# Reordering the sync engine's row stores against the routing scatters and the slot loads in the attention + MoE kernel

A Trainium2 kernel in raw Bass, reviewed for correctness before it was run.

## The reference

~~~python
import numpy as np
import jax
import jax.numpy as jnp
def _softmax(x, axis=-1):
    return jax.nn.softmax(x, axis=axis)
def _gelu(x):
    return jax.nn.gelu(x, approximate=True)
def _silu(x):
    return jax.nn.silu(x)
def _sigmoid(x):
    return jax.nn.sigmoid(x)
def _layernorm(x, axis=-1, eps=1e-05):
    m = jnp.mean(x, axis=axis, keepdims=True)
    v = jnp.var(x, axis=axis, keepdims=True)
    return (x - m) / jnp.sqrt(v + eps)
def _scatter_add(tgt, idx, src, axis=0):
    return tgt.at[idx].add(src)
def _segment_sum(src, seg, n):
    return jax.ops.segment_sum(src, seg, n)
kernel_name = 'mk_xattn_ffn_d1_seqx_r4_0881f4'
def setup_inputs(seed: int=0):
    np.random.seed(seed)
    _w = jnp.asarray
    def _rec_inputs():
        import jax
        import jax.numpy as jnp
        _rk = jax.random.key(seed)
        x = 0.5 + 0.2887 * jax.random.normal(jax.random.fold_in(_rk, 1), (4, 512, 512), jnp.float32)
        _lenS = 512 - jax.random.randint(jax.random.fold_in(_rk, 7), (4,), 0, max(1, 512 // 4) + 1, jnp.int32)
        _lenS2 = 512 - jax.random.randint(jax.random.fold_in(_rk, 8), (4,), 0, max(1, 512 // 4) + 1, jnp.int32)
        _ctx_512P = jax.random.normal(jax.random.fold_in(_rk, 11), (4, 16, 128), jnp.float32)
        _ctx_512c = jax.random.dirichlet(jax.random.fold_in(_rk, 511), 0.3 * jnp.ones((16,), jnp.float32), (4, 512))
        _ctx_512t = jnp.einsum('bsk,bkd->bsd', _ctx_512c, _ctx_512P)
        _ctx_512t = _ctx_512t * jax.lax.rsqrt(jnp.mean(jnp.square(_ctx_512t)) + 1e-12) * 0.953939
        ctx_512 = -0.000392918 + 0.999932 * (_ctx_512t + 0.3 * jax.random.normal(jax.random.fold_in(_rk, 611), (4, 512, 128), jnp.float32))
        return (x, ctx_512)
    x, ctx_512 = _rec_inputs()
    def _L0_xattn_setup():
        import jax, jax.numpy as jnp
        import numpy as np
        B, N, D = (16, 512, 128)
        H = 4
        TOP_K_RATIO = 0.3
        key = jax.random.key(seed)
        k1, k2, k3, k4 = jax.random.split(key, 4)
        h = jax.random.normal(k1, (B, N, D), dtype=jnp.float32)
        adj_raw = jax.random.uniform(k2, (B, N, N), dtype=jnp.float32)
        lim = 1.0 / np.sqrt(D)
        Wq = jax.random.uniform(k3, (D, D), minval=-lim, maxval=lim, dtype=jnp.float32)
        Wk = jax.random.uniform(k4, (D, D), minval=-lim, maxval=lim, dtype=jnp.float32)
        gamma_raw = jnp.float32(-0.85)
        return {'h': h, 'adj_raw': adj_raw, 'Wq': Wq, 'Wk': Wk, 'gamma_raw': gamma_raw}
    _L0_xattn_all = _L0_xattn_setup()
    _L0_xattn_in = {k: v for k, v in _L0_xattn_all.items() if k in ('Wq', 'Wk', 'gamma_raw')}
    del _L0_xattn_all
    def _L0_ffn_setup():
        import jax, jax.numpy as jnp
        import numpy as np
        ALPHA = 1.702
        LIMIT = 7.0
        TOP_K = 4
        B, S, H = (1, 256, 512)
        E, D = (16, 512)
        key = jax.random.key(seed)
        ks = jax.random.split(key, 7)
        s = 0.02
        return {'hidden_states': jax.random.normal(ks[0], (B, S, H), dtype=jnp.float32), 'router_weight': jax.random.normal(ks[1], (E, H), dtype=jnp.float32) * s, 'router_bias': jax.random.normal(ks[2], (E,), dtype=jnp.float32) * s, 'gate_up_proj': jax.random.normal(ks[3], (E, H, 2 * D), dtype=jnp.float32) * s, 'gate_up_proj_bias': jax.random.normal(ks[4], (E, 2 * D), dtype=jnp.float32) * s, 'down_proj': jax.random.normal(ks[5], (E, D, H), dtype=jnp.float32) * s, 'down_proj_bias': jax.random.normal(ks[6], (E, H), dtype=jnp.float32) * s}
    _L0_ffn_all = _L0_ffn_setup()
    _L0_ffn_in = {k: v for k, v in _L0_ffn_all.items() if k in ('router_weight', 'router_bias', 'gate_up_proj', 'gate_up_proj_bias', 'down_proj', 'down_proj_bias')}
    del _L0_ffn_all
    return {'x': x, 'ctx_512': ctx_512, 'L0_xattn_Wq': _L0_xattn_in['Wq'], 'L0_xattn_Wk': _L0_xattn_in['Wk'], 'L0_xattn_gamma_raw': _L0_xattn_in['gamma_raw'], 'L0_ffn_router_weight': _L0_ffn_in['router_weight'], 'L0_ffn_router_bias': _L0_ffn_in['router_bias'], 'L0_ffn_gate_up_proj': _L0_ffn_in['gate_up_proj'], 'L0_ffn_gate_up_proj_bias': _L0_ffn_in['gate_up_proj_bias'], 'L0_ffn_down_proj': _L0_ffn_in['down_proj'], 'L0_ffn_down_proj_bias': _L0_ffn_in['down_proj_bias']}
def reference(x, ctx_512, L0_xattn_Wq, L0_xattn_Wk, L0_xattn_gamma_raw, L0_ffn_router_weight, L0_ffn_router_bias, L0_ffn_gate_up_proj, L0_ffn_gate_up_proj_bias, L0_ffn_down_proj, L0_ffn_down_proj_bias):
    import jax
    import jax.numpy as jnp
    def _L0_xattn_ref(h, adj_raw, Wq, Wk, gamma_raw):
        import jax, jax.numpy as jnp
        import numpy as np
        B, N, D = (16, 512, 128)
        H = 4
        TOP_K_RATIO = 0.3
        b, n, dm = h.shape
        d = dm // H
        Q = (h @ Wq.T).reshape(b, n, H, d).transpose(0, 2, 1, 3)
        K = (h @ Wk.T).reshape(b, n, H, d).transpose(0, 2, 1, 3)
        sim = jnp.einsum('bhnd,bhmd->bnm', Q, K) / (jnp.sqrt(jnp.float32(d)) * H)
        k = max(1, int(n * TOP_K_RATIO))
        topk_vals = jax.lax.top_k(sim, k)[0]
        threshold = topk_vals[:, :, -1:]
        sparse_mask = (sim >= threshold).astype(sim.dtype)
        A_learned = jax.nn.sigmoid(sim) * sparse_mask
        A_learned = (A_learned + jnp.swapaxes(A_learned, -1, -2)) * 0.5
        gamma = jax.nn.sigmoid(gamma_raw)
        return (1.0 - gamma) * adj_raw + gamma * A_learned
    def _L0_ffn_ref(hidden_states, router_weight, router_bias, gate_up_proj, gate_up_proj_bias, down_proj, down_proj_bias):
        import jax, jax.numpy as jnp
        import numpy as np
        ALPHA = 1.702
        LIMIT = 7.0
        TOP_K = 4
        B, S, H = (1, 256, 512)
        E, D = (16, 512)
        batch, seq, hdim = hidden_states.shape
        x = hidden_states.reshape(-1, hdim)
        T = x.shape[0]
        logits = x @ router_weight.T + router_bias
        top_val, top_idx = jax.lax.top_k(logits, TOP_K)
        top_val = jax.nn.softmax(top_val, axis=-1)
        router_scores = jnp.zeros_like(logits).at[jnp.arange(T)[:, None], top_idx].set(top_val)
        gate_up = jnp.einsum('th,ehd->etd', x, gate_up_proj) + gate_up_proj_bias[:, None, :]
        gate = gate_up[..., ::2]
        up = gate_up[..., 1::2]
        gate = jnp.minimum(gate, LIMIT)
        up = jnp.clip(up, -LIMIT, LIMIT)
        glu = gate * jax.nn.sigmoid(gate * ALPHA)
        out = jnp.einsum('etd,edh->eth', (up + 1.0) * glu, down_proj) + down_proj_bias[:, None, :]
        out = out * router_scores.T[:, :, None]
        out = out.sum(axis=0)
        return out.reshape(batch, seq, hdim)
    x = x + _L0_xattn_ref(ctx_512, _layernorm(x, axis=-1), L0_xattn_Wq, L0_xattn_Wk, L0_xattn_gamma_raw)
    x = x + _L0_ffn_ref(_layernorm(x, axis=-1), L0_ffn_router_weight, L0_ffn_router_bias, L0_ffn_gate_up_proj, L0_ffn_gate_up_proj_bias, L0_ffn_down_proj, L0_ffn_down_proj_bias)
    return x
_drawn_inputs = setup_inputs
def setup_inputs(seed=0):
    import zlib
    import numpy as np
    out = dict(_drawn_inputs(seed))
    spreads = {}
    factors = {'L0_ffn_router_bias': 6.067,
     'L0_ffn_gate_up_proj_bias': 8.0,
     'L0_ffn_down_proj_bias': 6.205}
    for name, (base, spread) in spreads.items():
        noise = np.random.default_rng([zlib.crc32(name.encode()), seed]).standard_normal(out[name].shape)
        drawn = base * np.exp(spread * noise) if base else spread * noise
        out[name] = jnp.asarray(drawn.astype(out[name].dtype))
    for name, factor in factors.items():
        out[name] = (out[name] * factor).astype(out[name].dtype)
    return out
~~~

## The kernel before

This version passed the check below.

Parts that the change does not touch are left out, as marked.

~~~python
import concourse.bass as bass
from concourse import mybir
from contextlib import ExitStack
P = 128
NB, N, H = 4, 512, 512
C = 128
HEADS = 4
E, TOP_K, D = 16, 4, 512
RT = N // P
NT = NB * RT
TOKENS = NB * N
HC = H // P
KEEP = max(1, int(N * 0.3))
SIM_SCALE = 1.0 / ((C // HEADS) ** 0.5 * HEADS)
ALPHA, LIMIT = 1.702, 7.0
EPS = 1e-5
NEG = -3.0e38
GAINS = (0.8, 0.7, 0.6, 0.5, 0.4, 0.3)
QUANTILE, DENSITY = 0.54, 0.345
AIM = KEEP - 4.5
BIG = 2.0 ** 100
UNROLL = 4
FROZEN = UNROLL
EARLY = NB - 1
TILES = -(-(TOKENS * TOP_K // P + E - 1 + FROZEN) // UNROLL) * UNROLL
SLOTS = E * TOKENS
GU = 2 * D
WIDE = GU + H
TABLE = TILES + 4
LAPS = TILES // UNROLL
SURE = TOKENS * TOP_K // P // UNROLL - 1
FIELDS = {"expert": (0, 4, E - 1), "buffer": (0, 1, 1), "early_0": (4, 1, 1), "early_1": (5, 1, 1),
# ... lines 33 to 35 left out
HALF = HC // 2
BD_ROWS = 64 + E
RAW = (32 * HALF + 16, 32 * HALF)
def xattn_moe_kernel(nc, x, ctx_in, wq, wk, gamma_raw, rw, rb, gup, gupb, dwn, dwnb, out):
    f32r = mybir.dt.float32r
    fp32, u32, i32 = mybir.dt.float32, mybir.dt.uint32, mybir.dt.int32
    ALU = mybir.AluOpType
    ACT = mybir.ActivationFunctionType
    AX = mybir.AxisListType
# ... lines 45 to 49 left out
    xn_d = nc.dram_tensor("xn_rows", [TOKENS + P, H], fp32, kind="Internal").ap()
    acc_d = nc.dram_tensor("acc_rows", [TOKENS + P, H], fp32, kind="Internal").ap()
    slot_d = nc.dram_tensor("slot_rows", [SLOTS + P, 2], u32, kind="Internal").ap()
    ctx = ExitStack()
    with ctx:
        def sb(name, shape, dt=fp32):
            return ctx.enter_context(nc.sbuf_tensor(name, shape, dt))
        def sem(name):
            return ctx.enter_context(nc.semaphore(name))
        banks = [ctx.enter_context(nc.psum_tensor(f"bank{i}", [P, 512], fp32)) for i in range(2)]
        bank67 = [ctx.enter_context(nc.psum_tensor(f"bank{i}", [P, 512], fp32)) for i in range(2, 4)]
        psG = [ctx.enter_context(nc.psum_tensor(f"gate_up_ps{i}", [P, GU], fp32)) for i in range(2)]
# ... lines 62 to 69 left out
        ps_ok = psG[1][:, 0:RT]
        ps_scT = [ps_t[0][0:BD_ROWS, :]] * EARLY + [bank67[1][0:BD_ROWS, :]]
        ps_bias = [[bank67[0][:], bank67[1][:], psG[1][:, 0:512], ps_m]] * EARLY + [
            [bank67[0][:], banks[1][:], bank67[1][:], ps_m]]
        ps_x, ps_h = banks
# ... lines 75 to 81 left out
        laps_tab = sb("laps_tab", [1, 1], i32)
        slot_i = sb("slot_i", [P, NT * TOP_K], u32)
        payload = sb("payload", [P, NT * TOP_K, 2], u32)
        at = -(-nc.sbuf_base // 64) * 64
        half_bytes = 2 * HC * WIDE * 4
# ... lines 87 to 101 left out
        xh, xl = tile_sb("xh", [P, 2, H], f32r), tile_sb("xl", [P, 2, H], f32r)
        gu_at = free[0]
        gu = tile_sb("gu", [P, GU])
        gc, uc = tile_sb("gc", [P, D]), tile_sb("uc", [P, D])
        sg, h1 = tile_sb("sg", [P, D]), tile_sb("h1", [P, D])
        hb = tile_sb("hb", [P, 2, D])
        hh_at = free[0]
        hh, hl = tile_sb("hh", [P, 2, D], f32r), tile_sb("hl", [P, 2, D], f32r)
        yb_at = free[0]
        yb = tile_sb("yb", [P, 2, H])
        x_sb = placed("x_sb", [P, NT, H], at + half_bytes)
        ctxT, qT, kT = tile_sb("ctxT", [P, N]), tile_sb("qT", [P, N]), tile_sb("kT", [P, N])
        wq_sb, wk_sb = tile_sb("wq_sb", [P, C]), tile_sb("wk_sb", [P, C])
        wqT, wkT = tile_sb("wqT", [P, C]), tile_sb("wkT", [P, C])
        rw_sb = tile_sb("rw_sb", [E, H])
        bd_raw = tile_sb("bd_raw", [BD_ROWS, H])
        junk = nc.alloc_sbuf_tensor_at("junk", [P, RT, N], mybir.dt.bfloat16, offset=free[0])
        ctx_sb = placed("ctx_sb", [P, NT, C], xg_at)
        A = placed("A", [P, RT, N], xh_at)
        sim = placed("sim", [P, 2, RT, N], gu_at)
        xn2T = placed("xn2T", [P, RT, N], hh_at)
        work = placed("work", [P, 2, N], yb_at)
        rwT = sb("rwT", [P, HC * E])
        rb_sb = sb("rb_sb", [P, E])
        bd_sb = sb("bd_sb", [BD_ROWS, H], f32r)
        lower = sb("lower", [P, P])
        ones = sb("ones", [P, P])
        iota_e = sb("iota_e", [P, E])
        slot0_e = sb("slot0_e", [P, E])
        fill = sb("fill", [P, E])
        short = sb("short", [P, 1])
        token_id = sb("token_id", [P, NT], i32)
        gam = sb("gam", [P, 4])
        eps_c = sb("eps_c", [P, 1])
        minus_big = sb("minus_big", [P, 1])
        iota8 = sb("iota8", [P, 8])
        top8 = sb("top8", [P, RT, 8])
        pick = sb("pick", [P, RT, 8])
        above = sb("above", [P, RT])
        okv = sb("okv", [P, RT])
        okf = sb("okf", [P, 1])
        oki = sb("oki", [P, 1], i32)
        guess = sb("guess", [P, RT])
        nguess = sb("nguess", [P, 2, RT])
        slope = sb("slope", [P, 2, RT])
        signs = sb("signs", [P, 2, RT])
        step_u = sb("step_u", [P, 2, RT])
        st1 = sb("st1", [P, 2, RT, 6])
        mv1 = sb("mv1", [P, 2, RT, 2])
        sd1 = sb("sd1", [P, 2, RT])
        thr = sb("thr", [P, RT])
        pads = (SLOTS + P) // P
        pad_i = A[:, 0, 0:pads].bitcast(i32)
        pad_rows = A[:].rearrange("p r n -> p (r n)")[:, N:N + 2 * pads].bitcast(i32).rearrange("p (a t) -> p a t", t=2)
        zero_rows = A[:, 3, :]
        x1 = sb("x1", [P, RT, N])
        xn2 = sb("xn2", [P, RT, N])
        st = sb("st", [P, RT, 6])
        mv = sb("mv", [P, RT, 2])
        sd = sb("sd", [P, RT])
        rs = sb("rs", [P, RT])
        s1, b1 = sb("s1", [P, 2, RT]), sb("b1", [P, 2, RT])
        r2, b2 = sb("r2", [P, RT]), sb("b2", [P, RT])
        logit = sb("logit", [P, RT, E])
        best = sb("best", [P, RT, 8])
        best_i = sb("best_i", [P, RT, 8], u32)
        ek = sb("ek", [P, RT, TOP_K])
        dl = sb("dl", [P, RT, TOP_K])
        ex = sb("ex", [P, RT, TOP_K])
        ex_n = sb("ex_n", [P, RT, TOP_K])
        den = sb("den", [P, RT])
        score = sb("score", [P, RT, TOP_K])
        hot = sb("hot", [P, RT, TOP_K, E])
        hotv = sb("hotv", [P, RT, TOP_K, E])
        onehot = sb("onehot", [P, RT, E])
        before = sb("before", [P, NT + 1, E])
        dense = sb("dense", [P, RT, E])
        dense_s = sb("dense_s", [P, RT, BD_ROWS])
        denseT = sb("denseT", [BD_ROWS, RT * P], f32r)
        pos = sb("pos", [P, RT, E])
        posk = sb("posk", [P, RT, TOP_K])
        base_out = xn2
        near = sb("near", [P, 5])
        turns = sb("turns", [P, 2, E])
        til_i = sb("til_i", [P, E], i32)
        til, cum, room = sb("til", [P, E]), sb("cum", [P, E]), sb("room", [P, E])
        spare = hotv[:].rearrange("p r k e -> p (r k e)")
        past, held = (spare[:, i * 5 * E:(i + 1) * 5 * E].rearrange("p (t e) -> p t e", e=E) for i in range(2))
        which, block_at = sb("which", [P, 5]), sb("block_at", [P, 5])
        move, flag = sb("move", [P, 4]), sb("flag", [P, 8])
        total_i = sb("total_i", [P, 1], i32)
        words = sb("words", [P, 2], i32)
        S = {}
        for name in ("const_in", "ctx_in_s", "ctx_rest_in", "pad_out", "pool_c", "dve_c", "zeroed", "bd_in", "bd_high", "bd_split", "dense_high", "dense_split", "wT_ps", "wT_done", "gam_done",
                     "ctxT_ps", "ctxT_done", "q_ps", "k_ps", "qk_done", "s_ps", "s_done", "sig_done",
                     "a_done", "at_ps", "x1_done", "var1", "sd1", "aff1", "base_done", "var2", "sd2", "aff2",
                     "xn2_done", "xn2_out", "xt_ps", "xt_done", "logit_ps", "dl_done", "ex_done", "hot_done",
                     "rank_ps", "dense_done", "scT_ps", "scT_done", "bd_ps", "bo_done", "acc_out", "slots_done",
                     "payload_done", "scat", "chain", "words_done", "cnt_read", "table_in", "table_done", "guess_done", "counted", "moved", "ok_done", "ok_ps",
                     "raw_in0", "raw_in1", "hi_done", "lo_done", "xT_ps", "xh_done", "xl_done", "gu_ps", "gu_read", "gc_done", "sg_done",
                     "h_done", "hT_ps", "hh_done", "hl_done", "y_ps", "y_done", "added",
                     "gated", "fin", "all_added", "achain", "pchain", "turn"):
            S[name] = sem(name)
        x_in = [sem(f"x_in{b}") for b in range(NB)]
        gslot_in = [sem(f"gslot_in{k}") for k in range(UNROLL)]
        aslot_in = [sem(f"aslot_in{k}") for k in range(UNROLL)]
        gathered = [sem(f"gathered{k}") for k in range(UNROLL)]
        def known(T, below=1):
            return isinstance(T, int) and T < below
        def word(eng, row, T):
            if known(T, FROZEN) and row == 0:
                return 0
            cell = tile_tab[0:1, row, T:T + 1] if isinstance(T, int) else tile_tab[0:1, row, bass.ds(T, 1)]
            return eng.value_load(cell, min_val=0, max_val=(1 << 24) - 1)
        def field(eng, value, name):
            at_bit, bits, most = FIELDS[name]
            if isinstance(value, int):
                return (value >> at_bit) & ((1 << bits) - 1)
            return nc.s_assert_within(eng.snap((value >> at_bit) & ((1 << bits) - 1)), 0, most,
                                      skip_runtime_bounds_check_because="the table is built within these bounds")
        def final_lap(eng):
            return eng.value_load(laps_tab[0:1, 0:1], min_val=SURE, max_val=LAPS - 1)
        def slot_count(T, k):
            return 16 * ((T - k) // UNROLL + 1) if isinstance(T, int) else 4 * (T - k) + 16
        block = ctx.enter_context(nc.Block())
        @block.sync
        def _(sp):
            sp.dma_start(wq_sb[:], wq).then_inc(S["const_in"], 16)
            sp.dma_start(wk_sb[:], wk).then_inc(S["const_in"], 16)
            sp.dma_start(ctx_sb[:, 0:RT, :], ctx_v[:, 0:RT, :]).then_inc(S["ctx_in_s"], 16)
            sp.dma_start(rw_sb[:], rw).then_inc(S["const_in"], 16)
            sp.dma_start(rb_sb[:], rb.rearrange("(a e) -> a e", a=1).broadcast_to([P, E])).then_inc(S["const_in"], 16)
            sp.dma_start(gam[:, 0:1], gamma_raw.rearrange("(a e) -> a e", a=1).broadcast_to([P, 1])).then_inc(S["const_in"], 16)
            sp.dma_start(ctx_sb[:, RT:NT, :], ctx_v[:, RT:NT, :]).then_inc(S["ctx_rest_in"], 16)
            for b in range(NB):
                sp.dma_start(x_sb[:, b * RT:(b + 1) * RT, :], x_v[:, b * RT:(b + 1) * RT, :]).then_inc(x_in[b], 16)
            sp.wait_ge(S["zeroed"], 2)
            for row in (0, 32, 64):
                sp.dma_start(bd_raw[row:row + E, :], dwnb).then_inc(S["bd_in"], 16)
            sp.wait_ge(S["dve_c"], 3)
            sp.dma_start(slot_d.rearrange("(p a) t -> p a t", p=P), pad_rows.bitcast(u32)).then_inc(S["pad_out"], 16)
            sp.dma_start(xn_d[TOKENS:TOKENS + P, :], zero_rows).then_inc(S["pad_out"], 16)
            sp.dma_start(acc_d[TOKENS:TOKENS + P, :], zero_rows).then_inc(S["pad_out"], 16)
            sp.dma_start(xn_d[EARLY * N:TOKENS, :].rearrange("(r p) h -> p r h", p=P),
                         zero_rows.unsqueeze(1).broadcast_to([P, RT, H])).then_inc(S["pad_out"], 16)
            def load_half(e, h, bias_at, trio=0, j=0):
                gate_up, down, bias = (gup_v[e], dwn_v[e], gupb[e:e + 1, :]) if isinstance(e, int) else (
                    gup_v[bass.ds(e, 1)].rearrange("a p c d -> p (a c) d"),
                    dwn_v[bass.ds(e, 1)].rearrange("a p c d -> p (a c) d"), gupb[bass.ds(e, 1), :])
                done, at = S[f"raw_in{h}"], RAW[h] * (e if isinstance(e, int) else j)
                for c in range(HALF * h, HALF * (h + 1)):
                    if c % HALF:
                        if not isinstance(e, int):
                            sp.wait_ge(done, 3 * RAW[h] * trio + at)
                        elif e >= 2:
                            sp.wait_ge(done, at)
                    sp.dma_start(raw_w[:, c, 0:GU], gate_up[:, c, :]).then_inc(done, 16)
                    sp.dma_start(raw_w[:, c, GU:WIDE], down[:, c, :]).then_inc(done, 16)
                    at += 32
                    if c == 0:
                        sp.dma_start(bgu[:, bias_at, :], bias.broadcast_to([P, GU])).then_inc(done, 16)
                        at += 16
            load_half(0, 0, 0)
            load_half(0, 1, 0)
            for b in range(NB):
                rows = slice(b * N, (b + 1) * N)
                if b >= 2:
                    sp.wait_ge(S["lo_done"], HALF * (b - 1))
                    load_half(1, b - 2, 1)
                if b == EARLY:
                    sp.wait_ge(S["scat"], 16 * RT * TOP_K * EARLY)
                    for k in range(FROZEN):
                        sp.dma_start(gslot[:, k, :], slot_d[k * P:(k + 1) * P, :]).then_inc(gslot_in[k], 16)
                        sp.dma_start(aslot[:, k, :], slot_d[k * P:(k + 1) * P, :]).then_inc(aslot_in[k], 16)
                sp.wait_ge(S["xn2_done"], RT * (b + 1))
                sp.dma_start(xn_d[rows, :].rearrange("(r p) h -> p r h", p=P), xn2[:]).then_inc(S["xn2_out"], 16)
                sp.wait_ge(S["bo_done"], RT * (b + 1))
                sp.dma_start(acc_d[rows, :].rearrange("(r p) h -> p r h", p=P), base_out[:]).then_inc(S["acc_out"], 16)
            sp.wait_ge(S["words_done"], 1)
            for row in range(2):
                sp.dma_start(tile_tab[0:1, row, :], words[0:TABLE, row:row + 1]).then_inc(S["table_in"], 16)
            sp.wait_ge(S["table_in"], 32)
            sp.wait_ge(S["scat"], 16 * RT * TOP_K * NB)
            for T in range(1, UNROLL):
                k = (T + 3) % UNROLL
                sp.wait_ge(gathered[k], 16)
                tile = field(sp, word(sp, 1, T), "slots_3")
                sp.dma_start(gslot[:, k, :], slot_d[bass.ds(tile * P, P), :]).then_inc(gslot_in[k], 16)
            for e in range(2, min(4, E)):
                for h in range(2):
                    sp.wait_ge(S["lo_done"], HC * (e - 1) + HALF * (h + 1))
                    load_half(e, h, e % 3)
            with sp.Fori(1, (E - 1) // 3) as trio:
                for j in range(1, 4):
                    for h in range(2):
                        sp.wait_ge(S["lo_done"], HC * 3 * trio + (HC * (j - 1) + HALF * (h + 1)))
                        load_half(3 * trio + j, h, j % 3, trio, j)
            sp.wait_ge(S["all_added"], 1)
            sp.dma_start(out_v, acc_d[0:TOKENS, :]).then_inc(S["fin"], 16)
            sp.wait_ge(S["fin"], 16)
        @block.gpsimd
        def _(pool):
            c = S["pool_c"]
            pool.memset(ident[:], 0.0).then_inc(c, 1)
            pool.memset(lower[:], 1.0).then_inc(c, 1)
            pool.memset(ones[:], 1.0).then_inc(c, 1)
            pool.wait_ge(c, 3)
            pool.affine_select(out=ident[:], in_=ident[:], compare_op=ALU.not_equal, fill=1.0, base=0,
                               pattern=[[-1, P]], channel_multiplier=1).then_inc(c, 1)
            pool.affine_select(out=lower[:], in_=lower[:], compare_op=ALU.is_gt, fill=0.0, base=0,
                               pattern=[[1, P]], channel_multiplier=-1).then_inc(c, 1)
            kw = dict(allow_small_or_imprecise_dtypes=True)
            pool.iota(iota_e[:], pattern=[[1, E]], base=0, channel_multiplier=0, **kw).then_inc(c, 1)
            pool.iota(slot0_e[:], pattern=[[TOKENS, E]], base=0, channel_multiplier=0, **kw).then_inc(c, 1)
            pool.iota(token_id[:], pattern=[[P, NT]], base=0, channel_multiplier=1).then_inc(c, 1)
            pool.iota(pad_i, pattern=[[1, (SLOTS + P) // P]], base=0, channel_multiplier=1).then_inc(c, 1)
            pool.iota(near[:], pattern=[[1, 5]], base=-1, channel_multiplier=1, **kw).then_inc(c, 1)
            pool.memset(fill[:], float(P - 1)).then_inc(c, 1)
            pool.memset(turns[:], 0.0).then_inc(c, 1)
            pool.iota(iota8[:], pattern=[[1, 8]], base=0, channel_multiplier=0, **kw).then_inc(c, 1)
            pool.memset(bd_raw[:], 0.0).then_inc(S["zeroed"], 1)
            pool.memset(dense_s[:], 0.0).then_inc(S["zeroed"], 1)
            n = [0]
            def link(ins):
                n[0] += 1
                ins.then_inc(S["pchain"], 1)
                pool.wait_ge(S["pchain"], n[0])
            scattered = [0]
            def scatter(batches, count):
                for k in range(scattered[0], min(scattered[0] + count, batches * RT * TOP_K)):
                    if k == 0:
                        pool.wait_ge(S["pad_out"], 64)
                    if k % (RT * TOP_K) == 0:
                        pool.wait_ge(S["payload_done"], k // (RT * TOP_K) + 1)
                    pool.indirect_dma_start(slot_d, bass.IndirectOffsetOnAxis(slot_i[:, k:k + 1], 0),
                                            payload[:, k, :], None).then_inc(S["scat"], 16)
                    scattered[0] += 1
            pool.wait_ge(S["bd_in"], 48)
            pool.tensor_copy(bd_sb[:], bd_raw[:]).then_inc(S["bd_high"], 1)
            pool.wait_ge(S["bd_high"], 1)
            pool.tensor_tensor(bd_sb[32:32 + E, :], bd_raw[32:32 + E, :], bd_sb[32:32 + E, :].bitcast(fp32),
                               ALU.subtract).then_inc(S["bd_split"], 1)
            pool.wait_ge(S["bd_split"], 1)
            for b in range(NB):
                for it, gain in enumerate(GAINS):
                    for h in range(2):
                        rr = slice(2 * h, 2 * h + 2)
                        pool.wait_ge(S["counted"], RT * (len(GAINS) * b + it) + 2 * h + 2)
                        link(pool.tensor_scalar(step_u[:, h, 0:2], signs[:, b % 2, rr], float(N - 2 * AIM),
                                                -gain / 2, ALU.add, ALU.mult))
                        link(pool.tensor_tensor(step_u[:, h, 2:4], step_u[:, h, 0:2], slope[:, b % 2, rr], ALU.mult))
                        pool.tensor_tensor(nguess[:, b % 2, rr], nguess[:, b % 2, rr], step_u[:, h, 2:4],
                                           ALU.add).then_inc(S["moved"], 1)
                if b >= 2:
                    scatter(b - 1, RT * TOP_K)
                pool.wait_ge(S[f"raw_in{b // HALF}"], RAW[b // HALF])
                pool.tensor_copy(w[:, 0, 0, b, :], raw_w[:, b, :]).then_inc(S["hi_done"], 1)
                pool.wait_ge(S["hi_done"], b + 1)
                pool.tensor_tensor(w[:, 0, 1, b, :], raw_w[:, b, :], w[:, 0, 0, b, :].bitcast(fp32),
                                   ALU.subtract).then_inc(S["lo_done"], 1)
            scatter(EARLY, NT * TOP_K)
            pool.wait_ge(S["xn2_out"], 16 * EARLY)
            pool.wait_ge(S["ctxT_ps"], NB)
            def gather(T, k):
                pool.wait_ge(gslot_in[k], slot_count(T, k))
                if not known(T, UNROLL):
                    pool.wait_ge(S["xT_ps"], T - UNROLL + 1)
                pool.sem_inc(S["turn"], 1)
                pool.indirect_dma_start(xg[:, k, :], None, xn_d,
                                        bass.IndirectOffsetOnAxis(gslot[:, k, 0:1], 0)).then_inc(gathered[k], 16)
            def add(T, k):
                pool.wait_ge(S["y_done"], T + 1)
                if not known(T):
                    pool.wait_ge(S["added"], 16 * T)
                pool.sem_inc(S["turn"], 1)
                pool.indirect_dma_start(acc_d, bass.IndirectOffsetOnAxis(aslot[:, k, 0:1], 0),
                                        yb[:, k % 2, :], None, compute_op=ALU.add).then_inc(S["added"], 16)
            def step(T, k):
                gather(T + 2, (k + 2) % UNROLL)
                if not known(T):
                    add(T - 1, (k - 1) % UNROLL)
            for T in range(FROZEN):
                gather(T, T)
            scatter(NB, NT * TOP_K)
            pool.wait_ge(S["xn2_out"], 16 * NB)
            pool.wait_ge(S["acc_out"], 16 * NB)
            for T in range(1, FROZEN):
                if T + 2 >= FROZEN:
                    gather(T + 2, (T + 2) % UNROLL)
                add(T - 1, T - 1)
            pool.wait_ge(S["table_done"], 1)
            final = final_lap(pool)
            for T in range(FROZEN, UNROLL * SURE):
                step(T, T % UNROLL)
            with pool.Fori(SURE, final + 1) as lap:
                for k in range(UNROLL):
                    step(UNROLL * lap + k, k)
            add(UNROLL * final + (UNROLL - 1), UNROLL - 1)
            pool.wait_ge(S["added"], 16 * UNROLL * final + 16 * UNROLL)
            pool.sem_inc(S["all_added"], 1)
            for k in range(2):
                pool.wait_ge(gathered[k], 16 * final + 32)
            pool.wait_ge(aslot_in[0], 16 * final + 32)
            pool.wait_ge(gslot_in[2], 16 * final + 32)
            pool.sem_inc(S["turn"], 1)
        @block.scalar
        def _(act):
            n = [0]
            def link(ins):
                n[0] += 1
                ins.then_inc(S["achain"], 1)
                act.wait_ge(S["achain"], n[0])
            act.wait_ge(S["const_in"], 80)
            nc.scalar.activation(gam[:, 1:2], gam[:, 0:1], ACT.Sigmoid).then_inc(S["gam_done"], 1)
            def ctx_copy(b):
                act.wait_ge(S["ctxT_ps"], b + 1)
                if b:
                    act.wait_ge(S["k_ps"], b)
                nc.scalar.copy(ctxT[:], ps_q[:]).then_inc(S["ctxT_done"], 1)
            def qk_copy(b):
                if b:
                    act.wait_ge(S["s_ps"], RT * b)
                act.wait_ge(S["q_ps"], b + 1)
                nc.scalar.copy(qT[:], ps_q[:]).then_inc(S["qk_done"], 1)
                act.wait_ge(S["k_ps"], b + 1)
                nc.scalar.copy(kT[:], ps_k[:]).then_inc(S["qk_done"], 1)
            def scores(b):
                for r in range(RT):
                    i = RT * b + r
                    act.wait_ge(S["s_ps"], i + 1)
                    if b >= 2:
                        act.wait_ge(S["a_done"], RT * (b - 1))
                    nc.scalar.copy(sim[:, b % 2, r, :], ps_s[i % 2][:]).then_inc(S["s_done"], 1)
            def deviations(b):
                act.wait_ge(S["var1"], b + 1)
                nc.scalar.activation(sd1[:], mv1[:, :, :, 1], ACT.Sqrt, bias=eps_c[:]).then_inc(S["sd1"], 1)
            def search(b):
                act.wait_ge(S["guess_done"], b + 1)
                if b:
                    act.wait_ge(S["counted"], RT * len(GAINS) * b)
                for it in range(len(GAINS)):
                    beside_search(b, it)
                    for r in range(RT):
                        if it and r % 2 == 0:
                            act.wait_ge(S["moved"], 2 * (len(GAINS) * b + it - 1) + r // 2 + 1)
                        nc.scalar.activation(junk[:, r, :], sim[:, b % 2, r, :], ACT.Sign, bias=nguess[:, b % 2, r:r + 1],
                                             accum_out=signs[:, b % 2, r:r + 1]).then_inc(S["counted"], 1)
            def gates(b):
                if b:
                    act.wait_ge(S["x1_done"], RT * b)
                    act.wait_ge(S["at_ps"], RT * b)
                else:
                    act.wait_ge(S["pad_out"], 64)
                for r in range(RT):
                    nc.scalar.activation(A[:, r, :], sim[:, b % 2, r, :], ACT.Sigmoid, scale=SIM_SCALE).then_inc(S["sig_done"], 1)
                act.wait_ge(S["aff1"], b + 1)
                for r in range(RT):
                    nc.scalar.activation(x_sb[:, RT * b + r, :], x_sb[:, RT * b + r, :], ACT.Identity,
                                         bias=b1[:, b % 2, r:r + 1], scale=s1[:, b % 2, r:r + 1]).then_inc(S["base_done"], 1)
            def norm(b):
                act.wait_ge(S["var2"], b + 1)
                nc.scalar.activation(sd[:], mv[:, :, 1], ACT.Sqrt, bias=eps_c[:]).then_inc(S["sd2"], 1)
                act.wait_ge(S["aff2"], b + 1)
                if b:
                    act.wait_ge(S["acc_out"], 16 * b)
                    act.wait_ge(S["xt_ps"], RT * b)
                for r in range(RT):
# ... lines 469 to 581 left out
            high_x(0, 0)
            exponentials(EARLY)
            routed(EARLY)
            for T in range(FROZEN):
                step(T, T)
# ... lines 587 to 596 left out
        def _(pe):
            T_ = nc.tensor.transpose
# ... lines 599 to 619 left out
            def scores(b):
                pe.wait_ge(S["qk_done"], 2 * b + 2)
                if b >= 3:
                    pe.wait_ge(S["bo_done"], RT * (b - 2))
                for r in range(RT):
                    i = RT * b + r
# ... lines 626 to 637 left out
            def rank(b):
                pe.wait_ge(S["hot_done"], b + 1)
                if b >= EARLY - 1:
                    nc.tensor.matmul(ps_cnt, ones[:], before[:, (b + 1) * RT, :], start=True, stop=True)
                nc.tensor.matmul(ps_rank, lower[:], onehot[:].rearrange("p r e -> p (r e)"), start=True, stop=False)
                nc.tensor.matmul(ps_rank, ones[:], before[:, b * RT:(b + 1) * RT, :].rearrange("p r e -> p (r e)"),
                                 start=False, stop=True).then_inc(S["rank_ps"], 1)
            def scores_across(b):
                pe.wait_ge(S["dense_split"], b + 1)
                if b == 0:
                    pe.wait_ge(S["bd_split"], 1)
                if b == EARLY:
                    pe.wait_ge(S["s_done"], NT)
                for r in range(RT):
                    last = T_(ps_scT[b][:, r * P:(r + 1) * P], dense_s[:, r, :], ident[:])
                last.then_inc(S["scT_ps"], 1)
            def bias_rows(b):
                pe.wait_ge(S["scT_done"], b + 1)
                pe.wait_ge(S["s_done"], RT * min(b + 3, NB))
                for r in range(RT):
                    if b == EARLY and r == RT - 1:
                        pe.wait_ge(S["cnt_read"], 1)
                    nc.tensor.matmul(ps_bias[b][r], denseT[:, r * P:(r + 1) * P], bd_sb[:], start=True, stop=True).then_inc(S["bd_ps"], 1)
# ... lines 661 to 664 left out
            for b in range(NB):
# ... lines 666 to 680 left out
                if b:
                    pe.wait_ge(S["payload_done"], b)
                    pe.wait_ge(S["bo_done"], RT * b)
                for r in range(RT):
                    i = RT * b + r
# ... lines 686 to 694 left out
                if b + 1 < NB:
                    count_ok(b + 1)
                if b < EARLY:
                    rank(b)
                    scores_across(b)
# ... lines 700 to 715 left out
            def product(out_ps, high, low, buf, cols):
                n_mm = 3 * HC
                m = 0
                for c in range(HC):
                    rows = slice(c * P, (c + 1) * P)
                    for lhs, part in ((high, 0), (high, 1), (low, 0)):
                        last = nc.tensor.matmul(out_ps, lhs[:, rows],
                                                w[:, bass.ds(buf, 1), part, c, cols].rearrange("p a d -> p (a d)"),
                                                start=(m == 0), stop=(m == n_mm - 1))
# ... lines 725 to 736 left out
            def step(T, k):
# ... lines 738 to 744 left out
                if known(T):
                    scores_across(EARLY)
                else:
                    tr_h(T - 1, (k - 1) % UNROLL)
                tr_x(T + 1, (k + 1) % UNROLL)
                if known(T):
                    bias_rows(EARLY)
                if known(T, 2) and T == 1:
                    pe.wait_ge(S["bo_done"], NT)
                gate_up(T, k, 1, buf)
                if not known(T):
                    down(T - 1, (k - 1) % UNROLL, field(pe, own, "buffer_before"))
            tr_x(0, 0)
            rank(EARLY)
            for T in range(FROZEN):
                step(T, T)
# ... lines 761 to 773 left out
        def _(dve):
            n = [0]
            V = nc.vector
# ... lines 777 to 793 left out
            V.memset(eps_c[:], EPS).then_inc(S["dve_c"], 1)
            V.tensor_scalar(pad_rows[:, :, 0], pad_i, P - 1, TOKENS, ALU.bitwise_and, ALU.bitwise_or).then_inc(S["dve_c"], 1)
            V.memset(before[:, 0, :], 0.0).then_inc(S["dve_c"], 1)
            V.tensor_copy(payload[:, :, 0].rearrange("p (i k) -> p i k", k=TOP_K),
                          token_id[:].bitcast(u32).unsqueeze(2).broadcast_to([P, NT, TOP_K])).then_inc(S["dve_c"], 1)
            dve.wait_ge(S["wT_ps"], 1)
            V.tensor_copy(wqT[:], ps_k[:, 0:P]).then_inc(S["wT_done"], 1)
# ... lines 801 to 870 left out
            def add_bias(b, r):
                dve.wait_ge(S["xn2_out"], 16 * b + 16)
                dve.wait_ge(S["bd_ps"], RT * b + r + 1)
                V.tensor_tensor(base_out[:, r, :], ps_bias[b][r], x1[:, r, :], ALU.add).then_inc(S["bo_done"], 1)
            def low_x(T, k):
                dve.wait_ge(S["xh_done"], T + 1)
# ... lines 877 to 941 left out
            for b in range(NB):
# ... lines 943 to 957 left out
                if b:
                    dve.wait_ge(S["xn2_done"], RT * b)
                    dve.wait_ge(S["bo_done"], RT * b)
                for r in range(RT):
                    dve.wait_ge(S["at_ps"], RT * b + r + 1)
# ... lines 963 to 1006 left out
                ins.then_inc(S["hot_done"], 1)
                if b == EARLY:
                    low_x(0, 0)
                dve.wait_ge(S["ex_done"], 2 * b + 2)
# ... lines 1011 to 1028 left out
                link(V.tensor_copy(slot_i[:, sl], posk[:].rearrange("p r k -> p (r k)")))
                if b == EARLY - 1:
                    link(V.tensor_scalar(short[:], ps_cnt[:, 0:1], -1.0, float(FROZEN * P), ALU.mult, ALU.add))
                    link(V.tensor_scalar(short[:], short[:], 0.0, None, ALU.max))
# ... lines 1033 to 1038 left out
                V.tensor_tensor(dense_s[:, :, 64:64 + E], dense[:], dense_s[:, :, 0:E], ALU.subtract).then_inc(S["dense_split"], 1)
                if b == EARLY - 1:
                    send(V.tensor_tensor(slot0_e[:, 0:1], slot0_e[:, 0:1], short[:], ALU.add))
                    link(V.tensor_tensor(fill[:, 0:1], fill[:, 0:1], short[:], ALU.add))
# ... lines 1043 to 1047 left out
            link(V.tensor_tensor_scan(cum[:], ones[:, 0:E], til[:], 0.0, ALU.mult, ALU.add))
            send(V.tensor_scalar(room[:], til[:], -1.0, float(TOKENS // P), ALU.mult, ALU.add))
            send(V.scalar_tensor_tensor(out=turns[:, 1, :], in0=til[:], scalar=float(1 << FIELDS["start"][0]),
                                        in1=turns[:, 1, :], op0=ALU.mult, op1=ALU.add))
# ... lines 1052 to 1055 left out
            for r in range(RT):
                add_bias(EARLY, r)
            send(V.tensor_reduce(which[:], past, AX.X, ALU.add))
            link(V.tensor_tensor(held, past, room[:].unsqueeze(1).broadcast_to([P, 5, E]), ALU.mult))
            send(V.tensor_reduce(block_at[:], held, AX.X, ALU.add))
            gate(0, 0, 0)
            def table_words():
# ... lines 1063 to 1067 left out
                last, last_1, last_2 = move[:, 1:2], move[:, 2:3], move[:, 3:4]
                send(V.scalar_tensor_tensor(out=nth, in0=which[:, 1:2], scalar=-float(TOKENS // P), in1=block_at[:, 1:2],
                                            op0=ALU.mult, op1=ALU.add))
                send(V.tensor_tensor(splits, last, last_1, ALU.max))
# ... lines 1072 to 1100 left out
_INS = ["x", "ctx_512", "L0_xattn_Wq", "L0_xattn_Wk", "L0_xattn_gamma_raw", "L0_ffn_router_weight",
        "L0_ffn_router_bias", "L0_ffn_gate_up_proj", "L0_ffn_gate_up_proj_bias", "L0_ffn_down_proj",
        "L0_ffn_down_proj_bias"]
_OUTS = [((4, 512, 512), "float32")]
def kernel(**inputs):
# ... lines 1106 to 1111 left out
    for name in _INS:
        a = _np.ascontiguousarray(_np.atleast_1d(_np.asarray(inputs[name])))
        arrays[f"in_{name}_dram"] = a
        args.append(nc.dram_tensor(f"in_{name}_dram", a.shape, _mybir.dt.from_np(a.dtype), kind="ExternalInput").ap())
    for i, (shape, dtype) in enumerate(_OUTS):
        dt = _mybir.dt.from_np(_np.dtype(dtype))
        args.append(nc.dram_tensor(f"out_{i}_dram", shape, dt, kind="ExternalOutput").ap())
# ... lines 1119 to 1122 left out
~~~

## The change

The change reorders bulk DRAM stores on the sync queue so that small, latency-critical DMAs go first. For batches 1 and 2 the `xn_d` store waits until the previous batches' slot scatters have landed. The last batch's `acc_d` store moves out of the batch loop, behind the tile-table load and the three slot-index loads for the next tiles. The pool engine still waits for all four `acc_out` stores before its first accumulate.

~~~diff
--- before.py
+++ after.py
@@ -273,11 +273,14 @@
                     for k in range(FROZEN):
                         sp.dma_start(gslot[:, k, :], slot_d[k * P:(k + 1) * P, :]).then_inc(gslot_in[k], 16)
                         sp.dma_start(aslot[:, k, :], slot_d[k * P:(k + 1) * P, :]).then_inc(aslot_in[k], 16)
                 sp.wait_ge(S["xn2_done"], RT * (b + 1))
+                if 1 <= b < EARLY:
+                    sp.wait_ge(S["scat"], 16 * RT * TOP_K * b)
                 sp.dma_start(xn_d[rows, :].rearrange("(r p) h -> p r h", p=P), xn2[:]).then_inc(S["xn2_out"], 16)
-                sp.wait_ge(S["bo_done"], RT * (b + 1))
-                sp.dma_start(acc_d[rows, :].rearrange("(r p) h -> p r h", p=P), base_out[:]).then_inc(S["acc_out"], 16)
+                if b < EARLY:
+                    sp.wait_ge(S["bo_done"], RT * (b + 1))
+                    sp.dma_start(acc_d[rows, :].rearrange("(r p) h -> p r h", p=P), base_out[:]).then_inc(S["acc_out"], 16)
             sp.wait_ge(S["words_done"], 1)
             for row in range(2):
                 sp.dma_start(tile_tab[0:1, row, :], words[0:TABLE, row:row + 1]).then_inc(S["table_in"], 16)
             sp.wait_ge(S["table_in"], 32)
@@ -286,8 +289,11 @@
                 k = (T + 3) % UNROLL
                 sp.wait_ge(gathered[k], 16)
                 tile = field(sp, word(sp, 1, T), "slots_3")
                 sp.dma_start(gslot[:, k, :], slot_d[bass.ds(tile * P, P), :]).then_inc(gslot_in[k], 16)
+            sp.wait_ge(S["bo_done"], NT)
+            sp.dma_start(acc_d[EARLY * N:TOKENS, :].rearrange("(r p) h -> p r h", p=P),
+                         base_out[:]).then_inc(S["acc_out"], 16)
             for e in range(2, min(4, E)):
                 for h in range(2):
                     sp.wait_ge(S["lo_done"], HC * (e - 1) + HALF * (h + 1))
                     load_half(e, h, e % 3)
~~~

## The check

The check is the build for the chip, then a run in the instruction-level simulator with its race detector on. The run must end, and the outputs must be finite and agree with the reference within bounds. The ways it can end:

A. it passes
B. a data race: two accesses to the same memory (SBUF, PSUM or DRAM) that nothing orders, a PSUM bank conflict among them
C. a semaphore race: a wait that different increments can meet, or an increment or clear that is not ordered with a wait and can change what the wait sees
D. deadlock or hang: instructions wait on each other for ever, whether the build finds the cycle, the simulator stops, or the run times out
E. NaN or inf turns up in an output or on the way
F. wrong values: finite, but they differ from the reference by more than the check allows
G. a read of memory that was never written or still holds another tile's data, or an access out of bounds
H. the build refuses the kernel: no space, an operand or instruction that the hardware rules do not allow, or a check of the builder such as low-precision accumulation
I. the chip stops the program with an error

## The review, before the run

**Moved `acc_d` store: data.** The rows `EARLY * N:TOKENS` and the source `base_out` are the same as before. `sp.wait_ge(S["bo_done"], NT)` is 16 = RT*4, the old value at b = 3. `base_out` is `xn2`, whose last `norm` is batch 3, so holding the buffer longer looks harmless. `acc_out` still totals 64. ACT's `norm(b)` asks for at most 48, and Pool's `acc_out, 16 * NB` still precedes `add(0)`. Safe.

**Moved store: cycle.** `add(0)` now also depends on `words_done`, `table_in`, `scat` 1024 and `gathered[0..2]`.
- Pool issues gathers 0..3 and `scatter(NB)` before its `acc_out` wait, so those counts arrive.
- `words_done` must not depend on `added`. With two `yb` buffers, the first result that needs `added` is tile 2's.
- Tile 2's `down` follows `tr_x(4)` in PE step 3. That needs `gather(4)`, hence `gslot_in[0]` at 32, hence `words_done`.
- So `words_done` already came first, and no cycle appears.

**New `scat` waits: deadlock.** At b = 1 SP wants 256, which Pool issues in iteration 2 after the search moves of batch 2. At b = 2 it wants 512, issued in iteration 3.
- `add_bias(b)` waits for `xn2_out`, so search b+1 must not need `add_bias(b)`.
- PE runs `count_ok(b + 1)` before `rank(b)` and `bias_rows(b)`, so the search finishes first.
- `payload_done` b is also complete by then, since PE waits on it before batch b's logits.
- No cycle is visible, though the ACT loop is left out.

**New `scat` waits: who can meet them.** This deserves the least trust. Every scatter adds 16 to one semaphore, and Pool never waits on `scat` between batches. Before the change only 768 and 1024 were awaited:
- 768 is sound, because batch 3's scatters follow the gathers, which follow `gslot_in`, which SP issues after that wait.
- 1024 is the full total.

Now 256 and 512 are awaited as intermediate values. For 512, batches 0 and 1 supply exactly 32 × 16. Batch 2's 16 scatters come from `scatter(EARLY, NT * TOP_K)` right after Pool's loop. They are gated by `payload_done` 3, by batch 3's search and by Pool's own weight split.

Passing the 512 wait releases `xn2_out` for batch 2. Its visible consumers are DVE's `add_bias(2)` and Pool's `wait_ge(S["xn2_out"], 16 * EARLY)`. The Pool wait stands after `scatter(EARLY, ...)`. `add_bias(2)` needs `dense_split`, PE's bias rows and `bd_ps`. The payload follows `slot_i`, which is written before `dense_split`, so `payload_done` very probably precedes `add_bias(2)` in DVE order.

Nothing then orders batch 2's increments after SP's wait, or after completion of batch 1's scatters. For example, 31 completed scatters from batches 0 and 1 (496) plus one from batch 2 also make 512. The Trainium skill's page "DMA: Bandwidth & Descriptors" warns of exactly this: DMAs in flight on one semaphore can fill each other's counts.

The 256 wait has the same shape against batch 1's scatters. It may be saved if `norm(2)`, which needs `acc_out` 32, precedes the end of ACT's search 3; that code is hidden.

Elsewhere the kernel avoids the pattern: `x_in{b}`, `gathered{k}`, `gslot_in{k}`, and `ctx_in_s` apart from `ctx_rest_in`. No later access relies on the new waits for data safety, so values and memory ordering should stay intact. The exposure is in the semaphore itself.

**Other checks.** `xn2_out` stores stay chained through `acc_out` and `bo_done`. The gslot rewrites still wait on `gathered[k]`, and their `slot_d` reads on `scat` 1024. Shapes, dtypes, numerics and space are unchanged.

What could rescue it is `payload_done` being raised after `add_bias` in the hidden DVE lines, or the detector treating one queue's DMAs as ordered.

Chances: A 34%, B 4%, C 50%, D 8%, E 0.5%, F 1.5%, G 1%, H 0.5%, I 0.5%.

Forecast: C

## The result

The version failed with a semaphore race.

~~~text
SemaphoreRace: Pool (I-815) increments semaphore 150:scat from 256 to 272 and is not ordered after SP (I-116)'s wait for it >= 256, which can be met by Pool (I-690) (incremented it to 16), Pool (I-693) (incremented it to 32), Pool (I-696) (incremented it to 48), Pool (I-699) (incremented it to 64), Pool (I-702) (incremented it to 80), Pool (I-705) (incremented it to 96), Pool (I-708) (incremented it to 112), Pool (I-711) (incremented it to 128), Pool (I-714) (incremented it to 144), Pool (I-717) (incremented it to 160), Pool (I-720) (incremented it to 176), Pool (I-723) (incremented it to 192), Pool (I-726) (incremented it to 208), Pool (I-729) (incremented it to 224), Pool (I-732) (incremented it to 240), Pool (I-735) (incremented it to 256) and also by Pool (I-693) (incremented it to 32), Pool (I-696) (incremented it to 48), Pool (I-699) (incremented it to 64), Pool (I-702) (incremented it to 80), Pool (I-705) (incremented it to 96), Pool (I-708) (incremented it to 112), Pool (I-711) (incremented it to 128), Pool (I-714) (incremented it to 144), Pool (I-717) (incremented it to 160), Pool (I-720) (incremented it to 176), Pool (I-723) (incremented it to 192), Pool (I-726) (incremented it to 208), Pool (I-729) (incremented it to 224), Pool (I-732) (incremented it to 240), Pool (I- [cut]
~~~

## The repair

A later version passed the same check. Against the failing version:

~~~diff
--- before.py
+++ after.py
@@ -191,23 +191,24 @@
         move, flag = sb("move", [P, 4]), sb("flag", [P, 8])
         total_i = sb("total_i", [P, 1], i32)
         words = sb("words", [P, 2], i32)
         S = {}
         for name in ("const_in", "ctx_in_s", "ctx_rest_in", "pad_out", "pool_c", "dve_c", "zeroed", "bd_in", "bd_high", "bd_split", "dense_high", "dense_split", "wT_ps", "wT_done", "gam_done",
                      "ctxT_ps", "ctxT_done", "q_ps", "k_ps", "qk_done", "s_ps", "s_done", "sig_done",
                      "a_done", "at_ps", "x1_done", "var1", "sd1", "aff1", "base_done", "var2", "sd2", "aff2",
                      "xn2_done", "xn2_out", "xt_ps", "xt_done", "logit_ps", "dl_done", "ex_done", "hot_done",
                      "rank_ps", "dense_done", "scT_ps", "scT_done", "bd_ps", "bo_done", "acc_out", "slots_done",
-                     "payload_done", "scat", "chain", "words_done", "cnt_read", "table_in", "table_done", "guess_done", "counted", "moved", "ok_done", "ok_ps",
+                     "payload_done", "chain", "words_done", "cnt_read", "table_in", "table_done", "guess_done", "counted", "moved", "ok_done", "ok_ps",
                      "raw_in0", "raw_in1", "hi_done", "lo_done", "xT_ps", "xh_done", "xl_done", "gu_ps", "gu_read", "gc_done", "sg_done",
                      "h_done", "hT_ps", "hh_done", "hl_done", "y_ps", "y_done", "added",
                      "gated", "fin", "all_added", "achain", "pchain", "turn"):
             S[name] = sem(name)
+        scat = [sem(f"scat{b}") for b in range(NB)]
         x_in = [sem(f"x_in{b}") for b in range(NB)]
         gslot_in = [sem(f"gslot_in{k}") for k in range(UNROLL)]
         aslot_in = [sem(f"aslot_in{k}") for k in range(UNROLL)]
         gathered = [sem(f"gathered{k}") for k in range(UNROLL)]
         def known(T, below=1):
             return isinstance(T, int) and T < below
         def word(eng, row, T):
             if known(T, FROZEN) and row == 0:
                 return 0
@@ -263,34 +264,35 @@
                         at += 16
             load_half(0, 0, 0)
             load_half(0, 1, 0)
             for b in range(NB):
                 rows = slice(b * N, (b + 1) * N)
                 if b >= 2:
                     sp.wait_ge(S["lo_done"], HALF * (b - 1))
                     load_half(1, b - 2, 1)
                 if b == EARLY:
-                    sp.wait_ge(S["scat"], 16 * RT * TOP_K * EARLY)
+                    for done in scat[0:EARLY]:
+                        sp.wait_ge(done, 16 * RT * TOP_K)
                     for k in range(FROZEN):
                         sp.dma_start(gslot[:, k, :], slot_d[k * P:(k + 1) * P, :]).then_inc(gslot_in[k], 16)
                         sp.dma_start(aslot[:, k, :], slot_d[k * P:(k + 1) * P, :]).then_inc(aslot_in[k], 16)
                 sp.wait_ge(S["xn2_done"], RT * (b + 1))
                 if 1 <= b < EARLY:
-                    sp.wait_ge(S["scat"], 16 * RT * TOP_K * b)
+                    sp.wait_ge(scat[b - 1], 16 * RT * TOP_K)
                 sp.dma_start(xn_d[rows, :].rearrange("(r p) h -> p r h", p=P), xn2[:]).then_inc(S["xn2_out"], 16)
                 if b < EARLY:
                     sp.wait_ge(S["bo_done"], RT * (b + 1))
                     sp.dma_start(acc_d[rows, :].rearrange("(r p) h -> p r h", p=P), base_out[:]).then_inc(S["acc_out"], 16)
             sp.wait_ge(S["words_done"], 1)
             for row in range(2):
                 sp.dma_start(tile_tab[0:1, row, :], words[0:TABLE, row:row + 1]).then_inc(S["table_in"], 16)
             sp.wait_ge(S["table_in"], 32)
-            sp.wait_ge(S["scat"], 16 * RT * TOP_K * NB)
+            sp.wait_ge(scat[EARLY], 16 * RT * TOP_K)
             for T in range(1, UNROLL):
                 k = (T + 3) % UNROLL
                 sp.wait_ge(gathered[k], 16)
                 tile = field(sp, word(sp, 1, T), "slots_3")
                 sp.dma_start(gslot[:, k, :], slot_d[bass.ds(tile * P, P), :]).then_inc(gslot_in[k], 16)
             sp.wait_ge(S["bo_done"], NT)
             sp.dma_start(acc_d[EARLY * N:TOKENS, :].rearrange("(r p) h -> p r h", p=P),
                          base_out[:]).then_inc(S["acc_out"], 16)
             for e in range(2, min(4, E)):
@@ -334,19 +336,19 @@
                 pool.wait_ge(S["pchain"], n[0])
             scattered = [0]
             def scatter(batches, count):
                 for k in range(scattered[0], min(scattered[0] + count, batches * RT * TOP_K)):
                     if k == 0:
                         pool.wait_ge(S["pad_out"], 64)
                     if k % (RT * TOP_K) == 0:
                         pool.wait_ge(S["payload_done"], k // (RT * TOP_K) + 1)
                     pool.indirect_dma_start(slot_d, bass.IndirectOffsetOnAxis(slot_i[:, k:k + 1], 0),
-                                            payload[:, k, :], None).then_inc(S["scat"], 16)
+                                            payload[:, k, :], None).then_inc(scat[k // (RT * TOP_K)], 16)
                     scattered[0] += 1
             pool.wait_ge(S["bd_in"], 48)
             pool.tensor_copy(bd_sb[:], bd_raw[:]).then_inc(S["bd_high"], 1)
             pool.wait_ge(S["bd_high"], 1)
             pool.tensor_tensor(bd_sb[32:32 + E, :], bd_raw[32:32 + E, :], bd_sb[32:32 + E, :].bitcast(fp32),
                                ALU.subtract).then_inc(S["bd_split"], 1)
             pool.wait_ge(S["bd_split"], 1)
             for b in range(NB):
                 for it, gain in enumerate(GAINS):
~~~

## Which parts matter

Each of these was run through the same check:

- only the part of the repair at lines 205 to 205 (from `x_in = [sem(f"x_in{b}") for b in range(NB)]`) of the failing version: failed with a semaphore race, as before
- the repair without its part at lines 200 to 200 (from `"payload_done", "scat", "chain", "words_done", "cnt_read", "table_in",`) of the failing version: passed the check

## Why

**The fault.** The change makes SP wait on intermediate counts of a semaphore that Pool keeps raising:

`sp.wait_ge(S["scat"], 16 * RT * TOP_K * b)`

With RT = 4 and TOP_K = 4 this asks for 256 at b = 1 and 512 at b = 2. All 64 slot scatters raise that semaphore by 16 each, up to 1024. No line in Pool's scatter code waits for batch 0's scatters to complete before batch 1's are issued.

**The tool's message, counted out.** Pool calls `scatter(b - 1, RT * TOP_K)` only for b >= 2.
- Iteration b = 2 issues k = 0..15. The message lists these as the sixteen instructions I-690 to I-735, which raise the count to 256.
- Iteration b = 3 issues k = 16..31. Its first is the increment "from 256 to 272", which is I-815.

SP's wait for 256 is in its b = 1 trip. Before issuing k = 16, Pool's loop waits only on `counted`, `pchain`, `payload_done`, `pad_out`, `hi_done` and the first `raw_in0` and `raw_in1` counts. None of the awaited counts is posted by SP after its 256 wait. An indirect order through ACT, DVE or PE was still possible. The tool found none.

So the wait has two ways of being met. One is all sixteen batch 0 scatters. The other, from the second list, starts at I-693 without I-690: fourteen from batch 0 are printed, up to I-732, before the list is cut. I-735 would make fifteen (240), and I-815 is the increment the message complains of, so it is very likely the sixteenth. The wait then no longer says that batch 0 has landed.

**Why the old waits passed.** The earlier version awaited only 768 and 1024. Batch 3's scatters follow Pool's gathers 0..3, which wait for `gslot_in`. SP issues those loads after its 768 wait, so nothing can raise the count past 768 before that wait is over. 1024 is the full total.

**The repair.** It creates `scat = [sem(f"scat{b}") for b in range(NB)]` and sends each increment to `scat[k // (RT * TOP_K)]`. SP then waits for `16 * RT * TOP_K` on the batch's own semaphore. Each semaphore gets exactly 16 increments, 256 in all, and every wait asks for the full 256. No later increment exists, and only one set of increments can meet the wait. This cures the ambiguity; it does not merely quiet the check.

The waits before the `gslot` loads and after `table_in` had to follow the increments to the new semaphores. They were not themselves at fault.

**What the runs of parts show.** Creating the four semaphores alone failed with a semaphore race, as before, since nothing uses them. The repair with the name "scat" left in the list passed, so removing that name is irrelevant. What cures is the list together with the redirected increments and waits. Those edits were not separated by any run.

The moved `acc_d` store is in both the failing and the passing version and has no part in the fault.

**Not settled.** The message, as far as it is printed, names only the wait for 256. Whether the wait for 512 would also have been reported was not run; batch 2's scatters raise the same semaphore and nothing printed clearly orders them after it. Which omitted lines of ACT, DVE and PE leave I-815 unordered cannot be read off.

## On a chip

The wait could in principle pass early on a chip: the Trainium skill's page "DMA: Bandwidth & Descriptors" says that DMAs in flight on one semaphore can fill each other's counts. No wrong data is to be expected from it here, because the `xn_d` store that follows does not touch `slot_d`, and the version without these waits passed the check. This rests on that page and the printed code; no chip run is shown.

## The review in hindsight

The forecast of C was right. The deciding step was counting who can raise `scat`: "Every scatter adds 16 to one semaphore, and Pool never waits on `scat` between batches", followed by separating the old 768 and 1024 waits from the new intermediate ones. That is the mechanism in the message; the review's example, thirty-one scatters plus one from the next batch, is its counterpart for the 512 wait.

The emphasis was off. The review argued mainly from the 512 wait and said of the 256 wait that it "may be saved if `norm(2)`, which needs `acc_out` 32, precedes the end of ACT's search 3". The tool reported the 256 wait. The order of `norm(2)` and search 3 lies in omitted lines, so the review could not have closed that point. What is printed leaned the other way: Pool's loop waits directly on nothing that SP posts after its wait, and PE's `scores(3)` asks for `bo_done` of only 4, which is batch 0.

Its finding of no deadlock held: the repaired version keeps the same new waits, on separate semaphores, and passes.

## What to carry to other kernels

When a change adds a wait for an intermediate count on a semaphore that several DMAs raise, list every increment that can arrive before that wait is over, not only those meant to meet it. Check whether the later increments are ordered after the wait, or after the completion of the DMAs the count stands for, or whether the count is the semaphore's full total. The Trainium skill's page "DMA: Bandwidth & Descriptors" says to keep one semaphore per in-flight slot rather than one per stream, and here one semaphore per batch passed. A wait added only for scheduling needs the same check as one that guards data.
